# A change to a kernel

A Trainium2 kernel in raw Bass. Each change is traced through the code before it is run; then its result is given, and at the end why.

## The inputs

From the reference program:

~~~python
kernel_name = 'mk_decoder_postln_d1_seqx_r8_faa8b7'
~~~

The reference program's inputs, by name, type and shape:

~~~text
x: float32 [8, 256, 128]
ctx_1024: float32 [8, 256, 128]
L0_attn_ln_w: float32 [128]
L0_attn_ln_b: float32 [128]
L0_attn_W_in: float32 [128, 580]
L0_attn_dt_bias: float32 [4]
L0_attn_A_log: float32 [4]
L0_attn_D: float32 [4]
L0_attn_rms_w: float32 [256]
L0_attn_W_out: float32 [256, 128]
L0_xattn_Wq: float32 [128, 128]
L0_xattn_bq: float32 [128]
L0_xattn_Wk: float32 [128, 128]
L0_xattn_bk: float32 [128]
L0_xattn_Wv: float32 [128, 128]
L0_xattn_bv: float32 [128]
L0_xattn_Wo: float32 [128, 128]
L0_xattn_bo: float32 [128]
L0_ffn_gate_kernel: float32 [128, 8]
L0_ffn_w0: float32 [8, 128, 512]
L0_ffn_w1: float32 [8, 128, 512]
L0_ffn_wo: float32 [8, 512, 128]
~~~

## The kernel

This version passes the check below. Parts that the changes do not touch are left out, as marked.

~~~python
from contextlib import ExitStack
import itertools
import numpy as np
import concourse.bass as bass
from concourse import mybir
F32 = mybir.dt.float32
F32R = mybir.dt.float32r
I32 = mybir.dt.int32
U32 = mybir.dt.uint32
BF16 = mybir.dt.bfloat16
ACT = mybir.ActivationFunctionType
ALU = mybir.AluOpType
AX_X = mybir.AxisListType.X
P = 128
B = 8
S = 256
D = 128
NT = B * S // P
TPS = S // P
# ... lines 20 to 26 left out
AH = 16
HD = D // AH
GJ = 4
GR = AH // GJ
RING = 4
NP = 4
PAIRS_B = AH // 2
NPAIR = PAIRS_B * B
LEAD = 13
NE = 8
FF = 512
FC = FF // P
BANK = 512
TOPK = 2
T = B * S
SLOT_TILES = TOPK * T // P + NE - 1
LT = T // P
PAIRS = T * TOPK
W_HEAD, W_REST, W_OUT, W_ALL = 0, 2 * FF, 4 * FF, 6 * FF
# ... lines 46 to 57 left out
SLOT_WIDTH = 16
def columns(*widths):
    ends = list(itertools.accumulate(widths))
# ... lines 61 to 64 left out
(CAUSAL, BELOW, ABOVE, EXPERT_OFFSET, W_Q, W_O, B_O, D_SKIP, RMS_W, GATE, MASK, LIMIT, CODES, SPARE, IOTA), N_REST = columns(
    P, P, P, P, D, D, D, NH, 2, NE, NE, 1, B * TOPK * TPS, SLOT_TILES, SLOT_TILES)
# ... lines 67 to 70 left out
    def wait_ge(self, sem, value):
        if self.reached.get(id(sem), 0) < value:
            self.engine.wait_ge(sem, value)
            self.reached[id(sem)] = value
class Own:
    def __init__(self, queue, sem):
        self.queue, self.sem, self.n = queue, sem, 0
    def step(self, instruction):
        instruction.then_inc(self.sem, 1)
        self.n += 1
    def settle(self):
        self.queue.wait_ge(self.sem, self.n)
class Bank:
    def __init__(self, queue):
        self.queue, self.sem, self.value = queue, None, 0
    def freed_at(self, sem, value):
        self.sem, self.value = sem, value
    def wait(self):
        if self.sem is not None:
            self.queue.wait_ge(self.sem, self.value)
def tile_step(t):
    return FIRST_PACE * min(t, FIRST_TILES) + PACE * max(t - FIRST_TILES, 0) - LEADS_IN
def mixer_step(n):
    for stage, lag in LAGS:
        for b in range(B):
            if n == tile_step(TPS * b + TPS - 1) + lag:
                yield stage, b
                if stage == "query":
                    yield "load_keys", b
    for stage, lag in TILE_LAGS:
        for t in range(NT):
# ... lines 102 to 111 stand in the diff
    return lambda b: ((name, b, part),)
AFTER = (
    (lambda b: (("rank_chosen", b), ("place_chosen", b)), 15),
    (lambda b: (("gate_top", b), ("choose", b)), 9),
    (whole("split_x2"), 8),
    (whole("x2_norm"), 7),
    (whole("out_project"), 6),
    (whole("turn_heads"), 5),
    (half("divide", 1), 3),
# ... lines 121 to 126 stand in the diff
    yield "norm_inputs", 0
    for i in range(NT + 1):
        if i < NT:
            yield "turn_normed", i
        if i >= 1:
            yield "project", i - 1
        if i % 2 == 1:
            yield "turn_context", i // 2
        elif i >= 2:
            yield "keys_values", i // 2 - 1
            yield "rotate", i // 2 - 1
        if i in (0, 2, 4):
            yield "norm_inputs", i // 2 + 1
    yield "softplus",
    for g in range(NT // GROUP):
        yield "turn_bc", g
    yield "sums",
    yield "score_tiles",
def middle_order():
    piece = 0
    for n in range(FIRST_STEP, NPAIR + 1 + LAST_AFTER):
# ... lines 148 to 156 left out
        for stage, lag in (("split_maxima", SPLIT_LAG), ("maxima_out", ROWS_LAG)):
            b, late = divmod(n + LEAD + 1 - lag, PAIRS_B)
# ... lines 159 to 175 left out
def expert_order():
# ... lines 177 to 181 left out
    for i in range(SLOT_TILES + 2):
# ... lines 183 to 188 left out
        if i + TURNED_AHEAD < SLOT_TILES:
            yield "turn_x2", i + TURNED_AHEAD
        if i >= 2:
            yield "down", i - 2
# ... lines 193 to 197 left out
SIGNALS = (
# ... lines 199 to 202 left out
    "q_mm max_mm nmax nm_split nm_t nm_out exp_mm probs av_mm av_lo av_hi x1b heads_t o_norm o_t oT wo_mm "
    "r2 ln2_var ln2_in ln2 x2 x2_t x2T gate_mm logit gap chosen rank_mm counted placed w_hi w_lo "
    "xg_t xT_hi xT_lo up_mm sil hid turn_mm hsT_hi hsT_lo down_mm y_half y_add "
    "w0 w1 end_var end_in end_ln out_act out_dve"
).split()
ARRIVALS = (
    "rows0 rows1 rows2 rows3 ctx_g0 ctx_g1 w_first w_kv w_rest init_dram cs_out cs0 cs1 cs2 cs3 kw0 kw1 kr0 kr1 kr2 kr3 qw0 qw1 "
    "qr0 qr1 qr2 qr3 mr0 mr1 mr2 mr3 x2_out e0 e1 e2 e3 slots table_in g0 g1 g2 g3 g4 g5 g6 g7 "
    "y_out0 y_out1 y_out2 out_done"
).split()
def build(nc, A, out):
    ctx = ExitStack()
    with ctx:
        def sb(name, shape, dt=F32):
            return ctx.enter_context(nc.sbuf_tensor(name, shape, dt))
        psum = ctx.enter_context(nc.psum_tensor("banks", [P, 8, BANK], F32))
        def bank(n, k=1):
            return psum[:, n, :] if k == 1 else psum[:, n:n + k, :].rearrange("p k n -> p (k n)")
        s = {name: ctx.enter_context(nc.semaphore(f"s_{name}")) for name in SIGNALS}
        a = {name: ctx.enter_context(nc.semaphore(f"a_{name}")) for name in ARRIVALS}
        TE, V, C, G = nc.tensor, nc.vector, nc.scalar, nc.gpsimd
        EXPS, MAXIMA, AV, MISC, Y_SUMS, MIX = bank(0, 2), bank(2, 2), bank(4), bank(5), bank(6), bank(7)
        first, kv, rest = sb("first", [P, N_FIRST]), sb("kv", [P, N_KV]), sb("rest", [P, N_REST])
        ident, w_in, dt_bias = first[:, IDENT], first[:, W_IN], first[:, DT_BIAS]
        wk, wv, bv = kv[:, W_K], kv[:, W_V], kv[:, B_V]
        causal, after, before, expert_offset = rest[:, CAUSAL], rest[:, BELOW], rest[:, ABOVE], rest[:, EXPERT_OFFSET]
        wq, wo, bo, d_skip, rms_w, gate = (rest[:, c] for c in (W_Q, W_O, B_O, D_SKIP, RMS_W, GATE))
        of_expert, limit, spare_rows, iota = (rest[:, c] for c in (MASK, LIMIT, SPARE, IOTA))
# ... lines 231 to 244 left out
        avT = sb("avT", [P, 2 * BANK])
        r2_oT = sb("r2_oT", [P, 2 * S])
        nm = sb("nm", [P, 2, TPS, AH])
        nm_parts = sb("nm_parts", [P, TPS, GJ, 2, GR], F32R)
        nm_rows = sb("nm_rows", [2 * AH, S], F32R)
        rec = sb("rec", [P, AH])
        o_sb = sb("o_sb", [P, TPS, D])
# ... lines 252 to 254 left out
        logit = sb("logit", [P, TPS, NE])
        top = sb("top", [P, TPS, 8])
        topi = sb("topi", [P, TPS, 8], U32)
        topf = sb("topf", [P, TPS, 8])
        wgt = sb("wgt", [P, NT, TOPK])
        choice = sb("choice", [P, TOPK, TPS, NE])
        chosen = sb("chosen", [P, TPS, NE], BF16)
        before_b = sb("before_b", [P, P], BF16)
        ones_b = sb("ones_b", [P, P], BF16)
        count = sb("count", [P, NE])
# ... lines 265 to 271 stand in the diff
        def msb(name, shape, dt=F32):
            return mixer.enter_context(nc.sbuf_tensor(name, shape, dt))
        mix_params = msb("mix_params", [P, N_MIX])
        rope_cs = mix_params[:, ROPE_CS].rearrange("p (i n) -> p i n", i=2)
# ... lines 276 to 321 left out
        table_dram = nc.dram_tensor("table_dram", [NE * T, SLOT_WIDTH], F32, kind="Internal").ap()
# ... lines 323 to 330 left out
        x2T = cT[:, 1, :]
        x2 = x_in
        oT = r2_oT[:, S:2 * S]
        r2 = r2_oT[:, 0:S].rearrange("p (k d) -> p k d", k=TPS)
        x1b = cT[:, 0, :].rearrange("p (k d) -> p k d", k=TPS)
        w_raw = work.rearrange("p (r n) -> p r n", n=FF)
        to_slots, slots = (avT[:, 3 * D + i * SLOT_TILES:3 * D + (i + 1) * SLOT_TILES] for i in range(2))
        y_half = o_sb[:, 1, :]
        table_rows = probs_all[:, 0:2].rearrange("p n j k q -> p (n j k q)")
        tableT = table_rows.rearrange("p (c w) -> p c w", w=SLOT_WIDTH)[:, :, 0]
# ... lines 341 to 347 left out
        y_slot = avT[:, 0:Y_RING * D].rearrange("p (n d) -> p n d", n=Y_RING)
# ... lines 349 to 351 left out
        def probs(n):
            return probs_all[:, n % 4]
        def in_group(t):
            return slice(32 * (t % GROUP), 32 * (t % GROUP) + NS), t // GROUP
        def tiles(ap):
            return ap.rearrange("b (t p) d -> p (b t) d", p=P)
# ... lines 358 to 363 stand in the diff
        def sync_program():
            q, SY = Queue(nc.sync), nc.sync
            def load_tiles(dst, name, t0, n, sem):
                SY.dma_start(dst[:, t0:t0 + n, :], tiles(A[name])[:, t0:t0 + n, :]).then_inc(sem, 16)
# ... lines 368 to 374 left out
            SY.dma_start(rest[:, :], A["rest"]).then_inc(a["w_rest"], 16)
            q.wait_ge(s["consts_g"], ZO_SET)
            for i, dram in enumerate((q_dram, k_dram)):
                SY.dma_start(dram.rearrange("b p c q -> p c b q")[:, 3],
                             zo[:, i, :].unsqueeze(1).to_broadcast([P, B, S])).then_inc(a["init_dram"], 16)
            SY.dma_start(table_dram.rearrange("(r c) w -> r (c w)", c=P).rearrange("r (n q) -> r n q", q=S),
                         zo[:, 0, :].unsqueeze(1).to_broadcast([P, P * SLOT_WIDTH // S, S])).then_inc(a["init_dram"], 16)
            def keys_values(b):
                slot = b % 2
                head, rest = (split_qk[:, slot, i, :].bitcast(F32) for i in range(2))
# ... lines 385 to 387 left out
                SY.dma_start(k_dram[b, :, 1, :], rest).then_inc(a[f"kw{slot}"], 16)
            def query(b):
                slot = b % 2
                head, rest = (split_qk[:, slot, i, :].bitcast(F32) for i in range(2))
                q.wait_ge(s["split_hi"], B + b + 1)
                q.wait_ge(s["split_lo"], B + b + 1)
                SY.dma_start(q_dram[b, :, 0:2, :], head.unsqueeze(1).to_broadcast([P, 2, S])).then_inc(a[f"qw{slot}"], 16)
                SY.dma_start(q_dram[b, :, 2, :], rest).then_inc(a[f"qw{slot}"], 16)
            def load_keys(b):
# ... lines 397 to 399 left out
                q.wait_ge(s["exp_mm"], PAIRS_B * (b - RING + 1))
# ... lines 401 to 403 left out
            def load_queries(b):
# ... lines 405 to 407 left out
                q.wait_ge(s["exp_mm"], PAIRS_B * (b - RING + 1))
# ... lines 409 to 411 left out
            def maxima_out(b):
                r = b % RING
                q.wait_ge(s["nm_out"], b + 1)
                q.wait_ge(s["nmax"], PAIRS_B * (b + 1))
# ... lines 416 to 424 left out
            def split_x2(b):
                q.wait_ge(s["x2"], TPS * (b + 1))
                SY.dma_start(x2_dram[b * S:(b + 1) * S].rearrange("(k p) d -> p k d", p=P),
                             x2[:, TPS * b:TPS * b + TPS, :]).then_inc(a["x2_out"], 16)
            def load_weights(n):
                e, i = divmod(n, 3)
                r = n % W_RING
                q.wait_ge(s["x1"], NT)
                q.wait_ge(s["q_mm"], B)
                q.wait_ge(a["qw0"], 32 * B // 2)
                q.wait_ge(a["qw1"], 32 * B // 2)
# ... lines 436 to 441 left out
            stages = dict(keys_values=keys_values, query=query, load_keys=load_keys, load_queries=load_queries,
                          maxima_out=maxima_out, split_x2=split_x2, load_weights=load_weights, sums=sums, load_sums=load_sums)
            for order in (front_order, middle_order):
                for stage, *at in order():
                    if stage in stages:
                        stages[stage](*at)
            q.wait_ge(a["slots"], 16 * B * TOPK * TPS)
            q.wait_ge(s["av_mm"], GR * B)
            SY.dma_start(table_rows, table_dram.rearrange("(r c) w -> r (c w)", c=P)).then_inc(a["table_in"], 16)
            all_scattered(q)
            for g in range(4):
                src = y_dram[g * 4 * P:(g + 1) * 4 * P].rearrange("(t p) d -> p t d", p=P)
                SY.dma_start(y_back[0][:, 4 * g:4 * g + 4, :], src).then_inc(a[f"rows{g}"], 16)
            for g in range(4):
# ... lines 456 to 458 left out
                    q.wait_ge(s["out_dve"], 4)
                SY.dma_start(tiles(out)[:, 4 * g:4 * g + 4, :], x2[:, 4 * g:4 * g + 4, :]).then_inc(a["out_done"], 16)
            q.wait_ge(a["out_done"], 64)
# ... lines 462 to 467 stand in the diff
                q.wait_ge(s["xn"], t + 1)
                q.wait_ge(s["hT"], t - 1)
                TE.transpose(bank(slot)[:, 0:P], xn[:, t, :], ident).then_inc(s["xn_t"], 1)
            def project(t):
# ... lines 472 to 476 left out
                TE.matmul(pb[:, 0:BANK], hT[:, slot, :], w_in[:, 0:BANK], start=True, stop=True)
                TE.matmul(pb[:, BANK:DIN], hT[:, slot, :], w_in[:, BANK:DIN], start=True, stop=True).then_inc(s["proj_mm"], 1)
            def turn_context(b):
                q.wait_ge(a[f"ctx_g{b // 4}"], 16)
                q.wait_ge(s["valsb"], TPS * b)
                for k in range(TPS):
                    m = TE.transpose(bank(6)[:, k * P:(k + 1) * P], ctx_in[:, TPS * b + k, :], ident)
                m.then_inc(s["ctx_t"], 1)
            def keys_values(b):
# ... lines 486 to 489 left out
                TE.matmul(bank(7)[:, 0:S], wk[:, :], cT[:, slot, :], start=True, stop=True).then_inc(s["kv_mm"], 1)
# ... lines 491 to 502 left out
            def sums():
# ... lines 504 to 507 left out
                TE.matmul(bank(5)[:, 0:NT * NH], after, a_flat, start=True, stop=True).then_inc(s["steps_pe"], 1)
                q.wait_ge(s["steps_a"], CS_SET)
                TE.transpose(bank(6)[:, P:P + NT * NH], cs_rows[:, :], ident[0:NT * NH, 0:NT * NH]).then_inc(s["steps_pe"], 1)
# ... lines 511 to 517 left out
            def mix_matrix(t):
                b, k = divmod(t, TPS)
                if k == 0:
                    at, _ = in_group(t + 1)
                    q.wait_ge(s["valsb"], NT)
                    q.wait_ge(s["split_lo"], B)
                    q.wait_ge(s["xdec"], b + 1)
                    mix_bank.wait()
# ... lines 526 to 569 left out
            def query(b):
                mix_bank.wait()
                q.wait_ge(s["x1T"], b + 1)
                TE.matmul(MIX[:, S:2 * S], wq[:, :], x1T[:, :], start=True, stop=True).then_inc(s["q_mm"], 1)
# ... lines 574 to 590 left out
            def scores(n, later):
                if later is not None:
# ... lines 593 to 595 left out
                    q.wait_ge(s["nmax"], later)
                    q.wait_ge(s["score"], GROUP)
                if n is not None:
                    b = n // PAIRS_B
                    q.wait_ge(a[f"mr{b % RING}"], MAX_ROWS * (b // RING + 1))
                    q.wait_ge(s["probs"], n)
# ... lines 602 to 612 left out
            def maxima_out(b):
                q.wait_ge(s["nm_split"], 2 * (b + 1))
                misc.wait()
                for k in range(TPS):
                    m = TE.transpose(MISC[0:2 * AH, k * P:(k + 1) * P],
                                     nm_parts[:, k].rearrange("p j i r -> p (j i r)").bitcast(F32), ident)
                m.then_inc(s["nm_t"], 1)
                misc.freed_at(s["nm_out"], b + 1)
            def weigh(quad, k):
                b, r = divmod(quad, GR)
                if k == 0:
                    q.wait_ge(s["probs"], 2 * quad + 2)
# ... lines 625 to 627 left out
                for j in range(GJ):
                    m = TE.matmul(AV[32 * j:32 * j + HD + 1, r % 2 * S:(r % 2 + 1) * S],
                                  vals[:, TPS * b + k, GR * j + r, :], probs(2 * quad + j // 2)[:, j % 2, k, :],
                                  start=k == 0, stop=k == 1, tile_position=(0, 32 * j))
                if k == 1:
                    m.then_inc(s["av_mm"], 1)
# ... lines 634 to 685 stand in the diff
                TE.matmul(bank(1)[:, 0:1], before_b[:, :], used_b[:, :], start=True, stop=True).then_inc(s["steps_pe"], 1)
                q.wait_ge(s["steps_v"], TO_SLOTS)
                q.wait_ge(a["table_in"], 16)
                TE.matmul(bank(2)[:, 0:SLOT_TILES], tableT, to_slots, start=True, stop=True).then_inc(s["steps_pe"], 1)
                TE.matmul(bank(3)[:, 0:SLOT_TILES], expert_offset, to_slots, start=True, stop=True).then_inc(s["steps_pe"], 1)
            def turn_x2(i):
# ... lines 692 to 694 left out
                TE.transpose(bank(6)[:, 0:D], xg[:, i % XG, :], ident).then_inc(s["xg_t"], 1)
            expert_at = {}
            def expert_of(i):
                q.wait_ge(s["steps_v"], EXPERT_AT)
                expert_at[i] = TE.value_load(weights_at[0:1, i:i + 1], min_val=0, max_val=(NE - 1) * W_ALL)
# ... lines 700 to 749 left out
        def vector_program():
# ... lines 751 to 828 left out
            def mix(t):
                b, k = divmod(t, TPS)
                bb, ring = b % 2, t % 4
                add = skip[:, ring].rearrange("p h c -> p (h c)")
                q.wait_ge(s["y_mm"], t + 1)
                if k == 1:
# ... lines 835 to 843 left out
                    add = yoff[:, :]
# ... lines 845 to 847 left out
                V.tensor_tensor(y[:, bb, k, :], Y_SUMS[:, 0:DI], add, ALU.add).then_inc(s["y_sum"], 1)
            def mix_residual(b):
# ... lines 850 to 853 left out
                for k in range(TPS):
                    V.scalar_tensor_tensor(r1[:, bb, k, :], MIX[:, k * D:(k + 1) * D], rms[:, bb, k:k + 1],
                                           x_in[:, TPS * b + k, :], ALU.mult, ALU.add).then_inc(s["r1"], 1)
# ... lines 857 to 868 left out
            def query(b):
                slot = b % 2
                q.wait_ge(s["split_hi"], B + b + 1)
                V.scalar_tensor_tensor(split_qk[:, slot, 1, :], MIX[:, S:2 * S], kv[:, B_Q],
                                       split_qk[:, slot, 0, :].bitcast(F32), ALU.add, ALU.subtract).then_inc(s["split_lo"], 1)
            def maxima(n):
                b, pr = divmod(n, PAIRS_B)
                r, half = divmod(pr, 2)
                most = nm[:, b % 2].rearrange("p k (j r) -> p j k r", r=GR)[:, 2 * half:2 * half + 2, :, r]
                q.wait_ge(s["max_mm"], n + 1)
                q.wait_ge(s["nm_split"], 2 * (b - 1))
                V.tensor_reduce(most, MAXIMA.rearrange("p (j k q) -> p j k q", j=2, k=TPS), AX_X, ALU.max,
                                negate=True).then_inc(s["nmax"], 1)
            def split_maxima(b):
                raw = nm[:, b % 2].rearrange("p k (j r) -> p k j r", r=GR)
                q.wait_ge(s["nmax"], PAIRS_B * (b + 1))
# ... lines 885 to 888 left out
            def evacuate(b, half):
                if half:
                    q.wait_ge(s["av_mm"], GR * (b + 1))
                    q.wait_ge(s["heads_t"], TPS * b)
# ... lines 893 to 899 stand in the diff
                q.wait_ge(s["o_t"], b)
                V.tensor_tensor(o_sb[:, half, :].rearrange("p (j r d) -> p r j d", r=GR, d=HD), av[:, :, :, 0:HD],
                                rec[:, :].rearrange("p (r j) -> p r j", r=GR).unsqueeze(3).to_broadcast([P, GR, GJ, HD]),
                                ALU.mult).then_inc(s["o_norm"], 1)
            def out_project(b):
# ... lines 905 to 911 stand in the diff
                    own.step(V.bn_stats(st2[:, k, :], r2[:, k, :]))
                own.settle()
                for k in range(TPS):
                    V.bn_aggr(mv2[:, k, :], st2[:, k, :]).then_inc(s["ln2_var"], 1)
            def x2_norm(b):
                q.wait_ge(s["ln2"], b + 1)
                q.wait_ge(s["r1"], TPS * (b + 1))
                for k in range(TPS):
                    V.tensor_scalar(x2[:, TPS * b + k, :], r2[:, k, :], mv2[:, k, 0:1], rs2[:, k:k + 1],
                                    ALU.subtract, ALU.mult).then_inc(s["x2"], 1)
# ... lines 922 to 928 stand in the diff
                own.settle()
                for k in range(TPS):
                    own.step(V.max_index(topi[:, k, :], top[:, k, :], logit[:, k, :]))
                own.settle()
                V.tensor_tensor(wgt[:, tt, 1], top[:, :, 1], top[:, :, 0], ALU.subtract).then_inc(s["gap"], 1)
                own.step(V.tensor_copy(topf[:, :, :], topi[:, :, :]))
                own.settle()
            def choose(b):
                for k in range(TOPK):
                    own.step(V.tensor_tensor(choice[:, k], iota[:, 0:NE].unsqueeze(1).to_broadcast([P, TPS, NE]),
                                             topf[:, :, k].unsqueeze(2).to_broadcast([P, TPS, NE]), ALU.is_equal))
                own.settle()
                q.wait_ge(s["rank_mm"], b)
                V.tensor_tensor(chosen[:, :, :], choice[:, 0], choice[:, 1], ALU.add).then_inc(s["chosen"], 1)
            def rank_chosen(b):
# ... lines 944 to 961 stand in the diff
            def slots_of_experts():
                q.wait_ge(s["counted"], B)
                own.step(V.tensor_tensor(of_row[:, :], count[:, :], of_expert, ALU.mult))
                own.settle()
                own.step(V.tensor_reduce(rows_of[:, :], of_row[:, :], AX_X, ALU.add))
# ... lines 967 to 970 left out
                own.step(V.tensor_copy(slot_tile[:, :], bank(1)[:, 0:1]))
                own.settle()
                q.wait_ge(s["steps_v"], USED)
                q.wait_ge(s["heads_t"], TPS * B)
# ... lines 975 to 977 left out
                own.step(V.tensor_scalar(gather_i[:, :], bank(2)[:, 0:SLOT_TILES], -1.0, None, ALU.add))
# ... lines 979 to 983 left out
                V.scalar_tensor_tensor(scatter_u[:, :], bank(2)[:, 0:SLOT_TILES], -1.0, slots,
                                       ALU.add, ALU.add).then_inc(s["steps_v"], 1)
# ... lines 986 to 1007 left out
            def down(i):
                q.wait_ge(s["y_half"], i + 1)
                q.wait_ge(a[f"y_out{i % Y_RING}"], 16 * (i // Y_RING))
                V.tensor_tensor(y_slot[:, i % Y_RING, :], bank(7)[:, 0:D], y_half, ALU.add).then_inc(s["y_add"], 1)
# ... lines 1012 to 1050 left out
        def scalar_program():
# ... lines 1052 to 1075 left out
            def softplus():
# ... lines 1077 to 1083 left out
                C.activation(neg_a[:, :], neg_a[:, :], ACT.Exp).then_inc(s["steps_a"], 1)
            def turn_bc(g):
                q.wait_ge(s["bc_t"], g + 1)
                C.activation(bcT[:, g].rearrange("p i l -> p (i l)"), bank(g)[:, 0:2 * P], ACT.Identity).then_inc(s["bcT"], 1)
            def sums():
                q.wait_ge(s["steps_pe"], SUMS_MM)
                C.activation(cs_rows[:, :], bank(6)[0:NT * NH, 0:P], ACT.Identity).then_inc(s["steps_a"], 1)
                C.activation(dec[:, :, :].rearrange("p t h -> p (t h)"), bank(5)[:, 0:NT * NH], ACT.Exp).then_inc(s["steps_a"], 1)
                q.wait_ge(s["steps_pe"], CS_T)
                turned = bank(6)[:, P:P + NT * NH]
                C.activation(cs[:, :, :].rearrange("p t h -> p (t h)"), turned, ACT.Identity).then_inc(s["steps_a"], 1)
                C.activation(ecs[:, :, :].rearrange("p t h -> p (t h)"), turned, ACT.Exp).then_inc(s["steps_a"], 1)
            def mix_exps(t):
                wide = cs_wide[:, t % 4].rearrange("p h l -> p (h l)")
                q.wait_ge(s["diff"], t + 1)
                C.activation(wide, wide, ACT.Relu, scale=-1.0).then_inc(s["fall"], 1)
# ... lines 1100 to 1103 left out
            def mix_matrix(t):
                b, k = divmod(t, TPS)
                if k == 0:
                    at, _ = in_group(t + 1)
                    q.wait_ge(s["state_mm"], b + 1)
                    q.wait_ge(s["off_mm"], b)
                    C.activation(state[at, :], MIX[at, 0:DI], ACT.Identity).then_inc(s["state"], 1)
            def mix_square(t):
# ... lines 1112 to 1115 left out
                C.activation(ysq[:, :], y[:, b % 2, k, :], ACT.Square, accum_out=ss[:, b % 2, k:k + 1]).then_inc(s["sq"], 1)
            def turn_mixed(b):
                q.wait_ge(s["yT_t"], b + 1)
                q.wait_ge(s["out_mm"], b)
                C.activation(yT[:, :, :, :].rearrange("p k c l -> p (k c l)"), MIX, ACT.Identity).then_inc(s["yT"], 1)
            def turn_x1(b):
                q.wait_ge(s["x1_t"], b + 1)
                q.wait_ge(s["q_mm"], b)
                C.activation(x1T[:, :], MIX[:, 0:S], ACT.Identity).then_inc(s["x1T"], 1)
            def query(b):
                slot = b % 2
                q.wait_ge(s["q_mm"], b + 1)
                if b < 2:
                    q.wait_ge(a[f"kw{slot}"], 32 * B // 2)
                q.wait_ge(a[f"qw{slot}"], 32 * (b // 2))
                C.activation(split_qk[:, slot, 0, :], MIX[:, S:2 * S], ACT.Identity, bias=kv[:, B_Q]).then_inc(s["split_hi"], 1)
            def maxima_out(b):
# ... lines 1133 to 1135 left out
                C.activation(nm_rows[:, :], MISC[0:2 * AH, 0:S], ACT.Identity).then_inc(s["nm_out"], 1)
            def exps(n):
                q.wait_ge(s["exp_mm"], n + 1)
                q.wait_ge(s["av_mm"], n // 2 - 1)
                C.activation(probs(n).rearrange("p j k q -> p (j k q)"), EXPS, ACT.Exp,
                             scale=SCALE).then_inc(s["probs"], 1)
            def evacuate(b, half):
                if half == 0:
                    q.wait_ge(s["av_mm"], GR * b + GR // 2)
                    q.wait_ge(s["heads_t"], TPS * b)
                    q.wait_ge(a["init_dram"], INIT)
                    C.activation(avT[:, 0:BANK], AV, ACT.Identity).then_inc(s["av_lo"], 1)
# ... lines 1148 to 1158 stand in the diff
                if i < 2:
                    head = w_split[:, e, W_HEAD + i * FF:W_HEAD + (i + 1) * FF]
                else:
                    raw = raw.rearrange("p (c d) -> p c d", c=FC)
                    head = w_split[:, e, W_OUT:].rearrange("p (c h d) -> p c h d", c=FC, h=2)[:, :, 0, :]
                q.wait_ge(a[f"e{n % W_RING}"], 16 * (n // W_RING + 1))
                C.activation(head, raw, ACT.Identity).then_inc(s["w_hi"], 1)
            def slots_of_experts():
                q.wait_ge(s["gap"], B)
                C.activation(wgt[:, :, 1], wgt[:, :, 1], ACT.Exp).then_inc(s["steps_a"], 1)
                C.preload_act_table_set("silu_and_others")
            def turn_x2(i):
                q.wait_ge(s["xg_t"], i + 1)
                q.wait_ge(s["up_mm"], i - XT + 1)
                C.activation(xT[:, i % XT, 0, :], bank(6)[:, 0:D], ACT.Identity).then_inc(s["xT_hi"], 1)
            def up(i):
# ... lines 1175 to 1177 left out
                C.activation(sil[:, slot, :], bank(2 * slot), ACT.Silu).then_inc(s["sil"], 1)
            def turn_hidden(i):
# ... lines 1180 to 1182 left out
                C.activation(hsT[:, slot, 0, :], bank(4 + slot), ACT.Identity).then_inc(s["hsT_hi"], 1)
            def down(i):
                q.wait_ge(s["down_mm"], i + 1)
                q.wait_ge(s["y_add"], i)
                C.activation(y_half, bank(7)[:, D:2 * D], ACT.Identity).then_inc(s["y_half"], 1)
# ... lines 1188 to 1202 left out
            for g in range(4):
                all_scattered(q)
                src = y_dram[T + g * 4 * P:T + (g + 1) * 4 * P].rearrange("(t p) d -> p t d", p=P)
                C.dma_start(y_back[1][:, 4 * g:4 * g + 4, :], src).then_inc(a[f"rows{g}"], 16)
            q.wait_ge(s["steps_v"], WGT_SET)
            for g in range(4):
                q.wait_ge(a[f"rows{g}"], 16 + 32)
                for t in range(4 * g, 4 * g + 4):
                    C.activation(y_back[0][:, t, :], y_back[0][:, t, :], ACT.Identity, scale=wgt[:, t, 0:1]).then_inc(s["w0"], 1)
            for half in range(2):
                q.wait_ge(s["end_ln"], half + 1)
# ... lines 1214 to 1216 left out
        def pool_program():
            q = Queue(nc.gpsimd)
            def norm_inputs(g):
# ... lines 1220 to 1224 left out
                G.tensor_tensor(rstd[:, tt], rs_u[:, tt], minus_half[:, 0:4], ALU.pow).then_inc(s["rstd"], 1)
# ... lines 1226 to 1231 left out
            def mask_decays(t):
# ... lines 1233 to 1235 left out
                G.tensor_tensor(wide, wide, cs[:, t, :].unsqueeze(2).to_broadcast([P, NH, P]), ALU.subtract).then_inc(s["diff"], 1)
            def scale_inputs(t):
# ... lines 1238 to 1243 left out
                G.tensor_tensor(xdt[:, r], xs, dts[:, t, :].unsqueeze(2).to_broadcast([P, NH, HP]), ALU.mult).then_inc(s["xdt"], 1)
                q.wait_ge(s["y_sum"], t - 3)
                G.tensor_tensor(skip[:, r], xs, d_skip[:, :].unsqueeze(2).to_broadcast([P, NH, HP]), ALU.mult).then_inc(s["skip"], 1)
# ... lines 1247 to 1252 left out
            def mix(t):
                b, k = divmod(t, TPS)
                q.wait_ge(s["y_sum"], t + 1)
                G.tensor_tensor(y[:, b % 2, k, :], y[:, b % 2, k, :], proj[:, t, 0:DI], ALU.mult).then_inc(s["y_gated"], 1)
            def turn_mixed(b):
                bb = b % 2
                q.wait_ge(s["sq"], TPS * (b + 1))
                G.tensor_scalar(ss[:, bb, :], ss[:, bb, :], 1.0, DI * 1e-6, ALU.mult, ALU.add).then_inc(s["rms_in"], 1)
                q.wait_ge(s["rms_in"], b + 1)
                q.wait_ge(s["r1"], TPS * (b - 1))
                G.tensor_tensor(rms[:, bb, :], ss[:, bb, :], minus_half[:, 0:TPS], ALU.pow).then_inc(s["rms"], 1)
            def mix_residual(b):
                bb = b % 2
                q.wait_ge(s["ln1_var"], TPS * (b + 1))
                G.tensor_scalar(mv1[:, bb, :, 1], mv1[:, bb, :, 1], 1.0, 0.25 * 1e-5, ALU.mult, ALU.add).then_inc(s["ln1_in"], 1)
                q.wait_ge(s["ln1_in"], b + 1)
                q.wait_ge(s["x1"], TPS * (b - 1))
                G.tensor_tensor(rs1[:, bb, :], mv1[:, bb, :, 1], minus_half[:, 0:TPS], ALU.pow).then_inc(s["ln1"], 1)
            def out_project(b):
                q.wait_ge(s["ln2_var"], TPS * (b + 1))
                G.tensor_scalar(mv2[:, :, 1], mv2[:, :, 1], 1.0, 1e-5, ALU.mult, ALU.add).then_inc(s["ln2_in"], 1)
                q.wait_ge(s["ln2_in"], b + 1)
                q.wait_ge(s["x2"], TPS * b)
                G.tensor_tensor(rs2[:, :], mv2[:, :, 1], minus_half[:, 0:TPS], ALU.pow).then_inc(s["ln2"], 1)
            def evacuate(b, half):
                if half == 0:
                    return
                q.wait_ge(s["x1"], TPS * (b + 1))
                q.wait_ge(s["r2"], b)
                G.tensor_tensor(x1b, x1[:, TPS * b:TPS * b + TPS, :],
                                bo[:, :].unsqueeze(1).to_broadcast([P, TPS, D]), ALU.add).then_inc(s["x1b"], 1)
            def place_chosen(b):
                q.wait_ge(s["placed"], b + 1)
                q.wait_ge(a["init_dram"], INIT)
# ... lines 1287 to 1293 stand in the diff
                raw = w_raw[:, n % W_RING, :]
                if i < 2:
                    head, rest = (w_split[:, e, c + i * FF:c + (i + 1) * FF] for c in (W_HEAD, W_REST))
                else:
                    raw = raw.rearrange("p (c d) -> p c d", c=FC)
                    head, rest = (w_split[:, e, W_OUT:].rearrange("p (c h d) -> p c h d", c=FC, h=2)[:, :, h, :] for h in range(2))
                q.wait_ge(s["w_hi"], n + 1)
                G.tensor_tensor(rest, raw, head.bitcast(F32), ALU.subtract).then_inc(s["w_lo"], 1)
            def gather(i):
                q.wait_ge(s["steps_v"], GATHER_ROWS)
                q.wait_ge(s["xg_t"], i - XG + 1)
                q.wait_ge(a["x2_out"], 16 * B)
                G.indirect_dma_start(
                    xg[:, i % XG, :], None, x2_dram[:, :],
                    bass.IndirectOffsetOnAxis(ap=gather_i[:, i:i + 1].bitcast(U32), axis=0)).then_inc(a[f"g{i % XG}"], 16)
# ... lines 1309 to 1314 left out
            G.memset(minus_half[:, :], -0.5).then_inc(s["consts_g"], 1)
            G.memset(zo[:, 0, :], 0.0).then_inc(s["consts_g"], 1)
            G.memset(zo[:, 1, :], 1.0).then_inc(s["consts_g"], 1)
            G.memset(vals[:, :, :, HD:HD + 1], 1.0).then_inc(s["consts_g"], 1)
# ... lines 1319 to 1322 left out
            G.tensor_copy(before_b[:, :], before).then_inc(s["consts_g"], 1)
            G.memset(ones_b[:, :], 1.0).then_inc(s["consts_g"], 1)
            G.memset(count[:, :], 0.0).then_inc(s["consts_g"], 1)
            for c in range(2):
                G.tensor_scalar(w_out[:, c, :], w_out[:, c, :], rms_w[:, c:c + 1], 0.5 * float(np.sqrt(DI)), ALU.mult, ALU.mult).then_inc(s["consts_g"], 1)
# ... lines 1328 to 1343 left out
            for g in (2, 3):
                sl = slice(4 * g, 4 * g + 4)
                q.wait_ge(s["w1"], g + 1)
                G.tensor_tensor(x2[:, sl, :], x2[:, sl, :], y_back[1][:, sl, :], ALU.add).then_inc(s["w1"], 1)
            for half in range(2):
                hl = slice(8 * half, 8 * half + 8)
                q.wait_ge(s["end_var"], 8 * (half + 1))
                G.tensor_scalar(rs_u[:, hl], mv[:, hl, 1], 1.0, 1e-5, ALU.mult, ALU.add).then_inc(s["end_in"], 1)
                G.tensor_scalar(mv[:, hl, 0], mv[:, hl, 0], -1.0, None, ALU.mult).then_inc(s["end_in"], 1)
                q.wait_ge(s["end_in"], 3 * half + 2)
                G.tensor_tensor(rstd[:, hl], rs_u[:, hl], minus_half[:, :], ALU.pow).then_inc(s["end_in"], 1)
                q.wait_ge(s["end_in"], 3 * half + 3)
                G.tensor_tensor(rs_u[:, hl], mv[:, hl, 0], rstd[:, hl], ALU.mult).then_inc(s["end_ln"], 1)
# ... lines 1357 to 1408 left out
~~~

## The check

Each version is built for the chip and then run in the instruction-level simulator with its race detector on. The run must end, and the outputs must be finite and agree with the reference within bounds. A version can fail by a data race, a semaphore race, a deadlock, NaN or inf, wrong values, a read of memory that it has not written, or a refusal by the build. The simulator fills memory that was never written with NaN and refuses most reads of bytes that still belong to an earlier tile. The race detector takes semaphore waits and drains, with what follows from them, as order. Queue order serves between TensorE's matmuls and transposes, except in the row-tile case below; on another engine it does not order a compute instruction's write after an earlier compute instruction's read, whatever the distance. It also counts as data races, when nothing orders them, two engines on one PSUM bank and 32-partition quadrant, reads included; two matmuls from different row tiles of one tiling mode into one bank and quadrant; and two Pool instructions in which different Q7 cores both read or both write the same 16 partitions, the cores being counted from each operand's start partition. A wait on an engine's compute instruction covers its earlier compute instructions. Most reads of SBUF or PSUM bytes last written under another tensor's name are refused, padding included.

## Change 1, to the kernel above

~~~diff
--- before.py
+++ after.py
@@ -102,10 +102,10 @@
             if n == tile_step(t) + lag:
                 yield stage, t
 def after_attention(n):
-    for stage, lag in AFTER:
-        b, late = divmod(n - lag - 1, PAIRS_B)
-        if not late and 1 <= b <= B:
-            yield from stage(b - 1)
+    for (stage, lag), sooner in zip(AFTER, SOONER):
+        for b in range(B):
+            if n == PAIRS_B * (b + 1) + 1 + (sooner if b >= B - len(BANKS_END) else lag):
+                yield from stage(b)
 def whole(name):
     return lambda b: ((name, b),)
 def half(name, part):
@@ -121,6 +121,8 @@
     (half("divide", 0), 2),
     (half("evacuate", 1), 0),
 )
+SOONER = (11, 8, 7, 6, 5, 4, 3, 2, 0)
+BANKS_END = (2, 3)
 LAST_AFTER = 16
 LAST_MIXER = tile_step(NT - 1) + LAGS[0][1]
 def front_order():
@@ -265,7 +267,7 @@
         rank = sb("rank", [P, TPS, NE])
         picked = sb("picked", [P, TOPK, TPS, NE])
         place = sb("place", [P, TOPK * TPS])
-        place_u = sb("place_u", [P, TOPK * TPS], U32)
+        place_u = sb("place_u", [P, 2, TOPK * TPS], U32)
         of_row = sb("of_row", [P, NE])
         rows_of = sb("rows_of", [P, 1])
         mixer = ExitStack()
@@ -358,6 +360,10 @@
         W_FIRST, W_KV, W_REST_N = 16, 16, 16 * 2
         INIT = 16 * 3
         MAX_ROWS = 16
+        def follow_up(b, half=0):
+            if b < B - len(BANKS_END):
+                return MISC
+            return bank(0) if b == B - 1 and half else bank(BANKS_END[b - B])
         def all_scattered(q):
             for r in range(Y_RING):
                 q.wait_ge(a[f"y_out{r}"], 16 * len(range(r, SLOT_TILES, Y_RING)))
@@ -462,6 +468,15 @@
         def tensor_program():
             q = Queue(nc.tensor)
             misc, mix_bank = Bank(q), Bank(q)
+            ends = [Bank(q) for _ in BANKS_END]
+            last_half = Bank(q)
+            for e in ends:
+                e.freed_at(s["nmax"], NPAIR)
+            last_half.freed_at(s["probs"], NPAIR)
+            def freed(b, half=0):
+                if b < B - len(BANKS_END):
+                    return misc
+                return last_half if b == B - 1 and half else ends[b - B]
             def turn_normed(t):
                 slot = t % 2
                 q.wait_ge(a["w_first"], W_FIRST)
@@ -634,52 +649,52 @@
             def divide(b, half):
                 q.wait_ge(s["av_lo"], b + 1)
                 q.wait_ge(s["av_hi"], b + 1)
-                misc.wait()
+                freed(b, half).wait()
                 for g in range(4):
-                    m = TE.transpose(MISC[:, g * P:(g + 1) * P], avT[:, g * S + half * P:g * S + (half + 1) * P], ident)
+                    m = TE.transpose(follow_up(b, half)[:, g * P:(g + 1) * P], avT[:, g * S + half * P:g * S + (half + 1) * P], ident)
                 m.then_inc(s["heads_t"], 1)
-                misc.freed_at(s["o_norm"], TPS * b + half + 1)
+                freed(b, half).freed_at(s["o_norm"], TPS * b + half + 1)
             def turn_heads(b):
                 q.wait_ge(s["o_norm"], TPS * b + 2)
-                misc.wait()
-                for k in range(TPS):
-                    m = TE.transpose(MISC[:, k * P:(k + 1) * P], o_sb[:, k, :], ident)
+                freed(b).wait()
+                for k in range(TPS):
+                    m = TE.transpose(follow_up(b)[:, k * P:(k + 1) * P], o_sb[:, k, :], ident)
                 m.then_inc(s["o_t"], 1)
-                misc.freed_at(s["oT"], b + 1)
+                freed(b).freed_at(s["oT"], b + 1)
             def out_project(b):
-                misc.wait()
+                freed(b).wait()
                 q.wait_ge(s["oT"], b + 1)
                 for k in range(TPS):
-                    m = TE.matmul(MISC[:, k * P:(k + 1) * P], oT[:, k * P:(k + 1) * P], wo[:, :], start=True, stop=True)
+                    m = TE.matmul(follow_up(b)[:, k * P:(k + 1) * P], oT[:, k * P:(k + 1) * P], wo[:, :], start=True, stop=True)
                 m.then_inc(s["wo_mm"], 1)
-                misc.freed_at(s["r2"], b + 1)
+                freed(b).freed_at(s["r2"], b + 1)
             def split_x2(b):
                 q.wait_ge(s["x2"], TPS * b + 2)
-                misc.wait()
-                for k in range(TPS):
-                    m = TE.transpose(MISC[:, k * P:(k + 1) * P], x2[:, TPS * b + k, :], ident)
+                freed(b).wait()
+                for k in range(TPS):
+                    m = TE.transpose(follow_up(b)[:, k * P:(k + 1) * P], x2[:, TPS * b + k, :], ident)
                 m.then_inc(s["x2_t"], 1)
-                misc.freed_at(s["x2T"], b + 1)
+                freed(b).freed_at(s["x2T"], b + 1)
             def gate_top(b):
-                misc.wait()
+                freed(b).wait()
                 q.wait_ge(s["x2T"], b + 1)
                 for k in range(TPS):
-                    m = TE.matmul(MISC[:, k * NE:(k + 1) * NE], x2T[:, k * P:(k + 1) * P], gate[:, :], start=True, stop=True)
+                    m = TE.matmul(follow_up(b)[:, k * NE:(k + 1) * NE], x2T[:, k * P:(k + 1) * P], gate[:, :], start=True, stop=True)
                 m.then_inc(s["gate_mm"], 1)
-                misc.freed_at(s["logit"], b + 1)
+                freed(b).freed_at(s["logit"], b + 1)
             def rank_chosen(b):
                 q.wait_ge(s["chosen"], b + 1)
                 q.wait_ge(s["consts_g"], ROUTE_CONSTS)
-                misc.wait()
+                freed(b).wait()
                 for t in range(TPS):
                     for u in range(t):
-                        TE.matmul(MISC[:, t * NE:(t + 1) * NE], ones_b[:, :], chosen[:, u, :], start=u == 0, stop=False)
-                    TE.matmul(MISC[:, t * NE:(t + 1) * NE], before_b[:, :], chosen[:, t, :], start=t == 0, stop=True)
+                        TE.matmul(follow_up(b)[:, t * NE:(t + 1) * NE], ones_b[:, :], chosen[:, u, :], start=u == 0, stop=False)
+                    TE.matmul(follow_up(b)[:, t * NE:(t + 1) * NE], before_b[:, :], chosen[:, t, :], start=t == 0, stop=True)
                 for t in range(TPS):
-                    m = TE.matmul(MISC[:, TPS * NE:(TPS + 1) * NE], ones_b[:, :], chosen[:, t, :],
+                    m = TE.matmul(follow_up(b)[:, TPS * NE:(TPS + 1) * NE], ones_b[:, :], chosen[:, t, :],
                                   start=t == 0, stop=t == TPS - 1)
                 m.then_inc(s["rank_mm"], 1)
-                misc.freed_at(s["counted"], b + 1)
+                freed(b).freed_at(s["counted"], b + 1)
             def slots_of_experts():
                 q.wait_ge(s["probs"], NPAIR)
                 q.wait_ge(s["steps_v"], USED)
@@ -893,7 +908,7 @@
                     q.wait_ge(a["init_dram"], INIT)
                     V.tensor_copy(avT[:, BANK:], AV).then_inc(s["av_hi"], 1)
             def divide(b, half):
-                av = MISC.rearrange("p (r j c) -> p r j c", r=GR, c=32)
+                av = follow_up(b, half).rearrange("p (r j c) -> p r j c", r=GR, c=32)
                 q.wait_ge(s["heads_t"], TPS * b + half + 1)
                 own.step(V.reciprocal(rec[:, :].rearrange("p (r j) -> p r j", r=GR), av[:, :, :, HD]))
                 own.settle()
@@ -905,7 +920,7 @@
                 q.wait_ge(s["wo_mm"], b + 1)
                 q.wait_ge(s["x1b"], b + 1)
                 q.wait_ge(s["x2"], TPS * b)
-                V.tensor_tensor(r2.rearrange("p k d -> p (k d)"), MISC[:, 0:S], x1b.rearrange("p k d -> p (k d)"),
+                V.tensor_tensor(r2.rearrange("p k d -> p (k d)"), follow_up(b)[:, 0:S], x1b.rearrange("p k d -> p (k d)"),
                                 ALU.add).then_inc(s["r2"], 1)
                 q.wait_ge(s["r2"], b + 1)
                 for k in range(TPS):
@@ -922,7 +937,7 @@
             def gate_top(b):
                 tt = slice(TPS * b, TPS * b + TPS)
                 q.wait_ge(s["gate_mm"], b + 1)
-                V.tensor_copy(logit[:, :, :].rearrange("p t e -> p (t e)"), MISC[:, 0:TPS * NE]).then_inc(s["logit"], 1)
+                V.tensor_copy(logit[:, :, :].rearrange("p t e -> p (t e)"), follow_up(b)[:, 0:TPS * NE]).then_inc(s["logit"], 1)
                 q.wait_ge(s["logit"], b + 1)
                 for k in range(TPS):
                     own.step(V.max(top[:, k, :], logit[:, k, :]))
@@ -944,18 +959,18 @@
                 q.wait_ge(s["rank_mm"], b + 1)
                 q.wait_ge(s["consts_g"], ROUTE_CONSTS)
                 q.wait_ge(s["counted"], b)
-                own.step(V.tensor_tensor(rank[:, :, :], MISC[:, 0:TPS * NE].rearrange("p (t e) -> p t e", e=NE),
+                own.step(V.tensor_tensor(rank[:, :, :], follow_up(b)[:, 0:TPS * NE].rearrange("p (t e) -> p t e", e=NE),
                                          count[:, :].unsqueeze(1).to_broadcast([P, TPS, NE]), ALU.add))
                 own.settle()
-                V.tensor_tensor(count[:, :], count[:, :], MISC[:, TPS * NE:(TPS + 1) * NE], ALU.add).then_inc(s["counted"], 1)
+                V.tensor_tensor(count[:, :], count[:, :], follow_up(b)[:, TPS * NE:(TPS + 1) * NE], ALU.add).then_inc(s["counted"], 1)
                 own.step(V.tensor_tensor(picked[:, :, :, :], choice[:, :, :, :],
                                          rank[:, :, :].unsqueeze(1).to_broadcast([P, TOPK, TPS, NE]), ALU.mult))
                 own.settle()
                 own.step(V.tensor_reduce(place[:, :], picked[:, :, :, :].rearrange("p k t e -> p (k t) e"), AX_X, ALU.add))
                 own.settle()
             def place_chosen(b):
-                q.wait_ge(a["slots"], 16 * TOPK * TPS * b)
-                V.scalar_tensor_tensor(place_u[:, :].rearrange("p (k t) -> p k t", k=TOPK),
+                q.wait_ge(a["slots"], 16 * TOPK * TPS * (b - 1))
+                V.scalar_tensor_tensor(place_u[:, b % 2].rearrange("p (k t) -> p k t", k=TOPK),
                                        topf[:, :, 0:TOPK].rearrange("p t k -> p k t"), float(T),
                                        place[:, :].rearrange("p (k t) -> p k t", k=TOPK),
                                        ALU.mult, ALU.add).then_inc(s["placed"], 1)
@@ -1148,11 +1163,11 @@
             def turn_heads(b):
                 q.wait_ge(s["o_t"], b + 1)
                 q.wait_ge(s["wo_mm"], b)
-                C.activation(oT, MISC[:, 0:S], ACT.Identity).then_inc(s["oT"], 1)
+                C.activation(oT, follow_up(b)[:, 0:S], ACT.Identity).then_inc(s["oT"], 1)
             def split_x2(b):
                 q.wait_ge(s["x2_t"], b + 1)
                 q.wait_ge(s["gate_mm"], b)
-                C.activation(x2T[:, :], MISC[:, 0:S], ACT.Identity).then_inc(s["x2T"], 1)
+                C.activation(x2T[:, :], follow_up(b)[:, 0:S], ACT.Identity).then_inc(s["x2T"], 1)
             def split_weights(n):
                 e, i = divmod(n, 3)
                 raw = w_raw[:, n % W_RING, :]
@@ -1287,7 +1302,7 @@
                 q.wait_ge(a["w_rest"], W_REST_N)
                 for i in range(TOPK * TPS):
                     n = TOPK * TPS * b + i
-                    G.indirect_dma_start(table_dram[:, :], bass.IndirectOffsetOnAxis(ap=place_u[:, i:i + 1], axis=0),
+                    G.indirect_dma_start(table_dram[:, :], bass.IndirectOffsetOnAxis(ap=place_u[:, b % 2, i:i + 1], axis=0),
                                          rest[:, CODES.start + n:CODES.start + n + SLOT_WIDTH], None).then_inc(a["slots"], 16)
             def split_weights(n):
                 e, i = divmod(n, 3)
~~~

### Trace

1. Hunks in order.
- `after_attention`: each stage gets lag `lag` for b<6 and `sooner` for b=6,7.
- New `SOONER` and `BANKS_END=(2,3)`.
- `place_u` grows from [P,4] to [P,2,4], 16 more bytes per partition.
- `follow_up`: MISC (bank 5) for b<6, bank 2 for b=6, bank 3 for b=7, bank 0 for (7, half 1).
- `tensor_program`: new `ends`, `last_half` and `freed`, keyed on `nmax`, `probs`, `o_norm` and so on.
- Tensor stages divide through rank_chosen: MISC becomes `follow_up`, misc becomes `freed`.
- Vector divide, out_project, gate_top, rank_chosen: reads moved to `follow_up`.
- Vector `place_chosen`: the wait on `slots` becomes 64*(b-1), the write goes to `place_u[:, b % 2]`.
- Scalar turn_heads and split_x2: reads moved.
- Pool `place_chosen`: offsets come from `place_u[:, b % 2, i:i+1]`.

2. Schedule. AFTER has nine entries (15, 9, 8, 7, 6, 5, 3, 2, 0) and SOONER has nine, so the zip loses none. For b=0 the old and new formulas both give n = 9+lag. b=5: divides 51 and 52, gate_top 58, rank 64. b=6 (base 57): evacuate 57, divides 59 and 60, turn_heads 61, out_project 62, x2_norm 63, split 64, gate 65, rank 68. b=7 (base 65): 65, 67, 68, 69, 70, 71, 72, 73, 76. The loop ends at 64+16=80, so nothing falls off. The globals are defined before any call. Does rank(6) still precede gate_top(7), which overwrites topf? 68 is before 73, and rank(5) at 64 is before choose(6) at 65. Order holds.

3. Are banks 2 and 3 free for b=6 and 7? They hold MAXIMA, read by `V.tensor_reduce(most, MAXIMA...)` with `nmax`. `e.freed_at(s["nmax"], NPAIR)` makes the first transpose wait for all 64 reductions. Maxima run about LEAD=13 pairs ahead, so the last is issued near n=50, well before n=59; no cycle appears. Index check: BANKS_END[6-8] is 2, BANKS_END[7-8] is 3.

4. Is bank 0 free for divide(7,1)? It waits `probs` >= 64, the last exps read of EXPS. av_hi 8 already needs the final probs, so this wait adds no deadlock. The next reuse of bank 0 comes in the expert phase, after turn_heads(7) has put the tensor queue behind `o_norm` >= 16, which covers the Vector reads.

5. Late users of banks 2 and 3: `TE.matmul(bank(2)...)` waits `steps_v` TO_SLOTS, and Vector reaches those steps after `q.wait_ge(s["counted"], B)`. Each rank_chosen ends its PSUM reads with `counted`, so the b=6 and b=7 reads are finished. All operands are Tensor writes with Vector or Scalar reads, full fp32 banks; legal.

6. Does any Vector order get lost along with the single bank? `rec` is written by reciprocal in divide(b,1) after divide(b,0) read it. Formerly the transpose waited `o_norm`, and heads_t passed that on. For (7,1) `last_half` waits only probs, so heads_t 16 says nothing about o_norm 15. Vector needs a wait of its own between n=67 and the reciprocal at n=68. At n=68 AFTER's first entry, rank_chosen(6), comes first: `own.step(... rank ...)` then `own.settle()`. That instruction is issued after o_norm 15, and a wait on an engine's compute instruction covers its earlier compute instructions. The gap is filled. For divide(6,0), gate_top(5) at 58 settles after divide(5,1) at 52; for divide(7,0), gate_top(6) at 65 settles after 60.

7. Other shared buffers. oT: Scalar waits `wo_mm` b. x2T: waits `gate_mm` b. r2: waits `x2` TPS*b. chosen: waits `rank_mm` b. o_sb: waits `o_t` b. These counts are independent of the bank and unchanged. For topf, gate_top's wait on `logit` covers the earlier place_chosen read.

8. Now `place_u`. Vector: `q.wait_ge(a["slots"], 16 * TOPK * TPS * (b - 1))`, that is 64*(b-1), then the write to half b%2. Pool: after `placed` >= b+1, `init_dram` and `w_rest`, it issues four indirect DMAs, each adding 16 to `slots`. b=0: value -64, skipped by Queue. b=1: value 0, skipped. b=2: wait `slots` >= 64, meant to say that batch 0's four DMAs, which read half 0, are done. b=7: wait >= 384, meant to cover batches 0 to 5.

9. Can other increments meet the wait at b=2? Batch 1's DMAs are issued once `placed` >= 2. Vector's place_chosen(1) waited for nothing on `slots`, and the printed Pool function has no wait on `slots` either. So when Vector waits for 64, up to eight DMAs, 128 counts, can be pending on the one semaphore. Sixty-four may come from three DMAs of batch 0 and one of batch 1. Before the change the wait was 64*b, the whole issued total, with one meaning only: batch b's DMAs were issued after all earlier ones had been counted.

10. Could queue order rescue it, all DMAs going out from Pool? The Trainium skill's DMA page says two DMAs in flight on one semaphore can let the lower threshold pass before the first has landed, because the later one's engine completions fill the count; it asks for one semaphore per in-flight slot. It also says completion is not ordered across the SDMA engines. Nothing printed gives an order between batch 0's and batch 1's completions.

11. Does a real time gap remove it? Batches stand about 8 steps apart, so batch 0's scatters would usually be complete. But a gap is not an order: Vector has no other wait that follows from batch 0's completion. The same holds at b=3 (64 of 192 still unaccounted) through b=7. The kernel's other buffered DMAs use one semaphore per slot (`kw0 kw1`, `mr0`..`mr3`, `g0`..`g7`), while `slots` is single.

12. The consequence as data: the write of `place_u[:, 0]` at b=2 could overlap batch 0's offset read. That is the same fault seen from the buffer. The fault at the semaphore is met at the wait itself, before that write.

13. Weighing. The bank moves, the SOONER lags and the rec hazard all close on printed lines. What remains is `slots` >= 64*(b-1) with two batches in flight, first met at place_chosen(2). It is independent of schedule as an ordering fault, though values would probably come out right. The forecast is a semaphore race; a pass remains possible if the detector takes Pool's DMAs as completing in queue order.

Verdict before the run: it fails with a semaphore race (chance of passing: 17 in 100).

### Result

The version failed with a semaphore race.

~~~text
SemaphoreRace: DVE (I-5985) waits for semaphore $240 a_slots >= 64, which can be met by Pool (I-8125) (incremented it to 16), Pool (I-8128) (incremented it to 32), Pool (I-8131) (incremented it to 48), Pool (I-8134) (incremented it to 64) and also by Pool (I-8155) (incremented it to 80), Pool (I-8158) (incremented it to 96), Pool (I-8161) (incremented it to 112), Pool (I-8164) (incremented it to 128): on hardware the wait may pass after either.
~~~

## Trying a fix

Step 9 found it. The DVE wait for `a_slots` >= 64 is place_chosen(2); Pool I-8125 to I-8134 are batch 0's four scatters, I-8155 to I-8164 batch 1's. A repair must order batch 1's increments after batch 0's; one Pool wait does so without another semaphore.

~~~diff
--- before.py
+++ after.py
@@ -1301,4 +1301,5 @@
                 q.wait_ge(a["init_dram"], INIT)
                 q.wait_ge(a["w_rest"], W_REST_N)
+                q.wait_ge(a["slots"], 16 * TOPK * TPS * b)
                 for i in range(TOPK * TPS):
                     n = TOPK * TPS * b + i
~~~

Pool now issues batch b only after all 64*b earlier counts, so batch b-1's increments follow everything that Vector's 64*(b-1) counts. Both halves of `place_u` stay in use, and the scatters into `table_dram` regain their order between batches. The DMAs waited for are already issued, so no cycle arises, and no space or semaphore is added. The remaining risk is a second fault in the moved banks or the shorter lags, above all around `rec`. Chance of passing: 86 in 100.

The patched version passed the check.

The pass confirms that the `slots` wait on Pool closes the semaphore race. It cures the fault; the patched version was not run on a chip. It gives up overlap between two batches' scatters, and Pool's later work waits too. The sentence before the patch, "A repair must order batch 1's increments after batch 0's", is too strong: one semaphore for each half of `place_u`, awaited by Vector and by the sync queue, is another place to mend.

## Why change 1 failed

The rule that decides the case is the message's own, and the Trainium skill's DMA page agrees: increments that a wait does not count must not be able to stand in for those it counts. Before the change Vector waited for 64*b, the whole issued total, before it raised `placed` for batch b, so Pool never had two batches in flight.

On a chip the early pass is real by that page. Whether `place_u[:, 0]` would then be overwritten before batch 0's offsets are read is not settled: the page does not say when an indirect DMA reads its offsets. Not run.

The trace in hindsight. The forecast was right, and by the true cause; steps 8 and 9 decided it and hold. Step 6 leans on left-out lines of `middle_order` for where the Vector stages of one n fall, and step 3 for the pace of the maxima. Step 11's spacing of about 8 steps does not hold between batches 5 and 6, which step 2 places at 64 and 68; the verdict does not rest on it. The result settles step 13's doubt: the checker does not take Pool's DMAs as completing in queue order. Since the patched version keeps the bank moves and `SOONER`, step 6's `rec` worry raised no fault there in the simulator. Step 12's data overlap was not reported; in the patched version Vector's unchanged threshold can be met only by the batches whose offsets it means to protect.

To carry over. When a buffer read by DMAs is doubled and its wait is relaxed by one round, compare the threshold with all increments that can be issued on that semaphore by then. If one that it does not count is ordered neither after the wait nor after those it counts, give each half its own semaphore, or let the issuing queue wait for the earlier rounds' counts before it issues the next.
